# A change to a kernel

A Trainium2 kernel in raw Bass. Each change is traced through the code before it is run; then its result is given, and at the end why.

## The inputs

From the reference program:

~~~python
kernel_name = 'mk_macaron_d2_jaxref_r8_6435d7'
~~~

The reference program's inputs, by name, type and shape:

~~~text
L0_attn_x: float32 [8, 256, 128]
L0_attn_Wq: float32 [4, 128, 128]
L0_attn_bq: float32 [4, 128]
L0_attn_Wk: float32 [4, 128, 128]
L0_attn_bk: float32 [4, 128]
L0_attn_Wv: float32 [4, 128, 128]
L0_attn_bv: float32 [4, 128]
L0_attn_Wo: float32 [4, 128, 128]
L0_attn_bo: float32 [4, 128]
L0_attn_ln1_s: float32 [4, 128]
L0_attn_ln1_b: float32 [4, 128]
L0_attn_W1: float32 [4, 128, 512]
L0_attn_b1: float32 [4, 512]
L0_attn_W2: float32 [4, 512, 128]
L0_attn_b2: float32 [4, 128]
L0_attn_ln2_s: float32 [4, 128]
L0_attn_ln2_b: float32 [4, 128]
L0_ffn_router_w: float32 [8, 128]
L0_ffn_experts_bias: float32 [8]
L0_ffn_w1: float32 [8, 128, 256]
L0_ffn_w3: float32 [8, 128, 256]
L0_ffn_w2: float32 [8, 256, 128]
L0_ffn_sw1: float32 [1, 128, 256]
L0_ffn_sw3: float32 [1, 128, 256]
L0_ffn_sw2: float32 [1, 256, 128]
L1_attn_W_attn: float32 [128, 384]
L1_attn_b_attn: float32 [384]
L1_attn_W_proj: float32 [128, 128]
L1_attn_b_proj: float32 [128]
L1_ffn_gate_w: float32 [8, 128]
L1_ffn_w1: float32 [8, 128, 512]
L1_ffn_w2: float32 [8, 512, 128]
~~~

## The kernel

This version passes the check below. Parts that the changes do not touch are left out, as marked.

~~~python
from contextlib import ExitStack
import concourse.bass as bass
from concourse import mybir
F32 = mybir.dt.float32
# ... lines 5 to 10 stand in the diff
P = 128
SEQS, SEQ = 8, 256
TOK = SEQS * SEQ
TB = 512
NTB = TOK // TB
TILES = TOK // P
TPB = TB // P
SPB = TB // SEQ
EXP = 8
# ... lines 20 to 26 left out
NBLK = 4
HEADS, HD = 16, 8
HG = 4
EPS_OUT, EPS_IN, EPS_Z = 1e-5, 1e-6, 1e-6
NEG = -1e30
LAG0, RING0 = 4, 6
HALF1 = SEQS // 2
UNITS1 = EXP * FT // 2
LAG1, RING1 = 2, 4
ALL0 = NTB * UNITS0
# ... lines 37 to 45 left out
COL_RW = COL_BP + 1
COL_GW = COL_RW + EXP
NPAR = COL_GW + EXP
PARTS, ROW_MAX = 3, 24
# ... lines 50 to 57 stand in the diff
A0_VECTORS = ["min_k", "elu_k", "kk0", "kk1", "min_q", "elu_q", "qq", "dn0", "dn1", "vv0", "vv1", "t", "u", "V0", "V1",
# ... lines 59 to 63 left out
M0, S0, V0 = a0_count(A0_MATMULS, 2), a0_count(A0_SCALARS, 3), a0_count(A0_VECTORS, 4)
PERIODS = NTB * NBLK + 4
# ... lines 66 to 73 left out
        self.eng, self.sem, self.base, self.n = eng, sem, 0, 0
    def did(self, ins):
        self.n += 1
        ins.then_inc(self.sem, 1)
        return self.base + self.n
    def wait(self, mark=None):
        self.eng.wait_ge(self.sem, self.base + self.n if mark is None else mark)
# ... lines 81 to 90 left out
def f32(ap):
    return ap.bitcast(F32)
def macaron(nc, a, const, out):
    es = ExitStack()
    with es:
        def sem(name):
            return es.enter_context(nc.semaphore(name))
# ... lines 98 to 100 left out
        class Region:
            def __init__(self, at):
                self.at = at
            def __call__(self, name, shape, dt=F32):
                n = 2 if dt == BF16 else 4
                for s in shape[1:]:
                    n *= s
                t = nc.alloc_sbuf_tensor_at(name, shape, dt, offset=self.at)
                self.at += (n + 31) // 32 * 32
                assert self.at <= top + slab_bytes, (name, self.at - top)
                return t
        top = (top + 31) // 32 * 32
        sb = Region(top)
        xr = sb("xr", [P, TOK])
        z = sb("z", [P, TOK])
        yt_at = sb.at
        z_hi = sb("z_hi", [P, TOK], F32R)
        z_lo = sb("z_lo", [P, TOK], F32R)
        par = sb("par", [P, NPAR])
        ident = sb("ident", [P, P])
        centre = sb("centre", [P, P])
        mean_w = sb("mean_w", [P, P])
        ident_b = sb("ident_b", [P, P], BF16)
        bias_e = sb("bias_e", [P, EXP])
        iota_e = sb("iota_e", [P, EXP])
# ... lines 126 to 135 stand in the diff
        w0_raw = Region(sb.at)("w0_raw", [P, EXP + 1, W0])
        hid_at = sb.at
# ... lines 138 to 166 left out
        at = Region(h1.at)
# ... lines 168 to 204 left out
        aa = Region(h1_start)
# ... lines 206 to 211 left out
        bstm = aa("bstm", [P, 2, HG])
        stk = [aa("stk0", [P, 2, HG, TB], F32R), Region(oht_at)("stk1", [P, 2, HG, TB], F32R)]
# ... lines 214 to 219 stand in the diff
        mneg = aa("mneg", [P, 2, 2, 2, HEADS])
        mT = aa("mT", [2 * HEADS, TB], F32R)
# ... lines 222 to 227 left out
        ft_ = Region(max(fe.at, aa.at))
        wa_raw = ft_("wa_raw", [P, 4 * P])
        rope = ft_("rope", [P, HG * P + 3])
        ps = es.enter_context(nc.psum_tensor("ps", [P, 8, TB], F32))
        OUT0 = (4, 5, 6, 7)
        LG_BANK, CW_BANK = OUT0[0], OUT0[3]
        cw_dram = nc.dram_tensor("cw_spread", [EXP, TOK], F32, kind="Internal").ap()
        def unit0(n):
            if n < SHARED0:
                return n // HT0, 0, n % HT0
            tb, k = divmod(n - SHARED0, EXP * HT0)
            return tb, 1 + k // HT0, k % HT0
        def last0(tb):
# ... lines 241 to 247 stand in the diff
        XT_BANKS = (0, 1, 6, 7)
# ... lines 249 to 251 left out
        def blk(t, tb):
            return t[:, tb * TB:(tb + 1) * TB] if isinstance(tb, int) else t[:, bass.ds(tb * TB, TB)]
# ... lines 254 to 263 left out
        a0_vector = [sem(f"a0_vector{t}") for t in range(NTB)]
        ident_ready, const_ready = sem("ident_ready"), sem("const_ready")
# ... lines 266 to 268 left out
        ln_in = sem("ln_in")
# ... lines 270 to 276 stand in the diff
        lg_ready, e21_ready, e21_in = sem("lg_ready"), sem("e21_ready"), sem("e21_in")
# ... lines 278 to 288 left out
        xt_ps, xtf_done, xth_done, xt_done = sem("xt_ps"), sem("xtf_done"), sem("xth_done"), sem("xt_done")
        sc_ready, sub_done, sce_done, prb_ready = sem("sc_ready"), sem("sub_done"), sem("sce_done"), sem("prb_ready")
# ... lines 291 to 297 left out
        wqkT_done, wst_done, cmask_done, vaug_ready = sem("wqkT_done"), sem("wst_done"), sem("cmask_done"), sem("vaug_ready")
# ... lines 299 to 310 left out
        def _(sp):
# ... lines 312 to 396 left out
            for t in range(NTB):
                sp.wait_ge(out_copied, t + 1)
                sp.dma_start(of[t * TB:(t + 1) * TB, :].rearrange("(q p) d -> p q d", p=P),
                             z[:, t * TB:(t + 1) * TB].rearrange("p (q d) -> p q d", q=TPB)).then_inc(out_stored, 16)
            sp.wait_ge(out_stored, 16 * NTB)
# ... lines 402 to 432 stand in the diff
                    pe.wait_ge(z_ready, u0 + tb + 1)
                    for t in range(tb * TPB, (tb + 1) * TPB):
                        ins = pe.matmul(ps[:, LG_BANK, t * EXP:(t + 1) * EXP], z[:, t * P:(t + 1) * P],
                                        par[:, COL_RW:COL_RW + EXP], start=True, stop=True)
                    if tb == NTB - 1:
                        ins.then_inc(lg_ready, 1)
# ... lines 439 to 441 left out
                def up(n):
                    tb, e, j = unit0(n)
                    if n >= 2:
                        pe.wait_ge(prod_done, U + n - 1)
                    if call == 0 and j == 0 and (e > 0 or n == 0) and tb == 0:
                        if e <= 4:
                            pe.wait_ge(w0_split, e + 1)
                        else:
                            pe.wait_ge(w0_low, e - 4)
                    for b, c in ((0, 0), (2, H0)):
                        w = slice(c + j * P, c + (j + 1) * P)
                        ins = mm3(pe, ps[:, b + n % 2, :], w0_hi[:, e, w], w0_lo[:, e, w], blk(z_hi, tb), blk(z_lo, tb))
                    ins.then_inc(gu_ready, 1)
                def down(n):
                    tb, e, j = unit0(n)
                    pe.wait_ge(flo_done, U + n + 1)
                    if n == SHARED0 - HT0:
                        pe.wait_ge(cwT_ready, call + 1)
                    w = slice(2 * H0 + j * P, 2 * H0 + (j + 1) * P)
                    mm3(pe, ps[:, OUT0[tb], :], w0_hi[:, e, w], w0_lo[:, e, w], fh[:, n % RING0, :], fl[:, n % RING0, :],
# ... lines 462 to 477 stand in the diff
                def centred(t, bank, n, b):
                    if b < 0:
                        pe.wait_ge(a0_in, t + 1)
                        src = blk(xr, t)
                    else:
                        pe.wait_ge(a0_vector[t], V0(f"res{n}", b))
                        src = blk(res, t)
# ... lines 485 to 494 left out
                def up(t, bank, b, k):
                    pe.wait_ge(a0_vector[t], V0("z1", b))
                    pe.matmul(ps[:, bank, :], wb[:, b, (4 + k) * P:(5 + k) * P], blk(z, t),
                              start=True, stop=True).then_inc(a0_matmul[t], 1)
                def down(t, b, k):
                    pe.wait_ge(a0_scalar[t], S0(f"g{k}", b))
                    w = slice(4 * P + F1 + k * P, 4 * P + F1 + (k + 1) * P)
                    pe.matmul(ps[:, A0_WO, :], wb[:, b, w], hid[:, k, :],
                              start=(k == 0), stop=(k == FT - 1)).then_inc(a0_matmul[t], 1)
                for period in range(PERIODS):
# ... lines 505 to 510 left out
                    if rb:
# ... lines 512 to 514 left out
                        pe.wait_ge(a0_vector[tb], V0("z2", bb - 1))
                        qkv(tb, bb, 0)
                        qkv(tb, bb, 1)
                        if rc:
                            pe.wait_ge(a0_vector[rc[0]], V0("vv1", rc[1]))
                        qkv(tb, bb, 2)
                    if period > 0 and not rb:
                        pe.wait_ge(a0_vector[tp], V0("y2", bp - 1))
                    centred(ta, A0_XC2, 2, ba - 1)
                    if rd:
# ... lines 525 to 531 stand in the diff
                        up(td, A0_UP[0], bd, 0)
                        up(td, A0_UP[1], bd, 1)
                        if rb:
                            pe.wait_ge(a0_vector[tb], V0("elu_k", bb))
# ... lines 536 to 539 left out
                        if rc:
                            pe.wait_ge(a0_scalar[rc[0]], S0("gelu1", rc[1]))
                        down(td, bd, 0)
                        down(td, bd, 1)
                    if rc:
                        centred(rc[0], A0_XC1, 1, rc[1])
# ... lines 546 to 551 stand in the diff
                pe.wait_ge(wa_loaded, 16 * 3)
# ... lines 553 to 563 left out
            def ffn1(call, ln):
# ... lines 565 to 576 stand in the diff
                pe.wait_ge(prb_ready, call + 1)
# ... lines 578 to 582 left out
                for n, t in enumerate((gates, gidx_f)):
# ... lines 584 to 592 stand in the diff
                def gather(n):
                    pe.wait_ge(oh_done, n0 + n + 1)
                    pe.wait_ge(xt_done, NTB * call + n // SPB + 1)
                    if n < 2:
                        pe.wait_ge(xth_done, NTB * call + NTB)
# ... lines 598 to 604 left out
                def up(g):
# ... lines 606 to 680 left out
                scatter(HALF1 - 1)
                for n in range(HALF1, SEQS):
# ... lines 683 to 692 stand in the diff
                def project_in(tb, quad):
# ... lines 694 to 755 left out
                def turn(tb):
                    pe.wait_ge(yo_done, SPB * (tb + 1))
                    for q in range(TPB):
                        ins = pe.transpose(ps[:, 2, q * P:(q + 1) * P], yo[:, tb % 2, q, :], ident[:])
                    ins.then_inc(turn_ready, 1)
# ... lines 761 to 771 stand in the diff
                        if s % SPB == 0:
                            pe.wait_ge(vaug_done, tb + 1)
                            if tb >= 2:
                                pe.wait_ge(ln_in, u0 + NTB + tb - 1)
# ... lines 776 to 825 left out
                    if s % SPB == 1:
# ... lines 827 to 834 left out
                        if tb + 1 < NTB:
# ... lines 836 to 843 stand in the diff
                for q in range(TPB):
                    ins = pe.transpose(ps[:, XT_BANKS[t], q * P:(q + 1) * P], x_tok[:, t * TPB + q, :], ident[:])
# ... lines 846 to 864 stand in the diff
                for q in range(TPB):
                    ins = pe.transpose(ps[:, t, q * P:(q + 1) * P], xr[:, t * TB + q * P:t * TB + (q + 1) * P], ident[:])
                ins.then_inc(outT_ready, 1)
# ... lines 868 to 911 stand in the diff
                        act.wait_ge(prod_done, U + n - 1)
                    act.activation(fs[:, n % 2, :], ps[:, n % 2, :], ACT.Silu).then_inc(silu_done, 1)
                def high(n):
                    if n < SHARED0:
                        act.wait_ge(prod_done, U + n + 1)
                    else:
                        act.wait_ge(weighed, W + n - SHARED0 + 1)
                    if n >= RING0:
                        act.wait_ge(w2_done, U + n - RING0 + 1)
                    act.copy(fh[:, n % RING0, :], fp[:, n % RING0, :]).then_inc(fhi_done, 1)
                def weigh_two():
                    act.wait_ge(e21_in, call + 1)
                    act.activation(e21[:], e21[:], ACT.Tanh, scale=0.5).then_inc(e21_ready, 1)
                def weights():
                    act.wait_ge(cwT_ps, call + 1)
                    act.copy(cwT[:], ps[:, CW_BANK, 0:P]).then_inc(cwT_ready, 1)
                def split_high(e):
                    act.wait_ge(w0_loaded[2], 16 * W0_LOADS[2])
# ... lines 930 to 944 stand in the diff
                def square(t, bank, n, b):
                    act.wait_ge(a0_matmul[t], M0(f"xc{n}", b))
                    act.activation(ln_sq[:, t, :], ps[:, bank, :], ACT.Square).then_inc(a0_scalar[t], 1)
                def root(t, n, b):
                    act.wait_ge(a0_matmul[t], M0(f"var{n}", b))
                    which = 0 if b < 0 else 1
# ... lines 951 to 979 left out
                for period in range(PERIODS):
# ... lines 981 to 1002 left out
                    if rd:
                        for k in range(2, FT):
                            if ba > 0 and period > NTB - 1:
                                act.wait_ge(a0_matmul[ta], M0(f"down{k}", ba - 1))
                            hidden(*rd, k)
                    if rc:
# ... lines 1009 to 1014 stand in the diff
                act.activation(sce[:], sce[:], ACT.Exp).then_inc(sce_done, 1)
# ... lines 1016 to 1059 left out
                for g in range(2 * UNITS1):
# ... lines 1061 to 1067 left out
                    else:
                        if call == 0 and k == 3:
# ... lines 1070 to 1079 stand in the diff
                        act.wait_ge(qk_ready, tb * 2 * HG + k + 1)
                        if tb > 0 or k >= 2:
                            act.wait_ge(stk_done, tb * 2 * HG + k - 1)
                        act.activation(hm[:, k % 2, :], ps[:, k, :], ACT.Identity, scale=rope[:, HG * P + n:HG * P + n + 1],
                                       bias=bstm[:, n, hg:hg + 1]).then_inc(hm_done, 1)
# ... lines 1085 to 1092 left out
                def stacked(s):
                    act.wait_ge(o_ready, s + 1)
                    act.copy(ot[:].rearrange("p h t -> p (h t)"), ps[:, 4:6, :].rearrange("p g t -> p (g t)")).then_inc(ot_done, 1)
                def values(tb):
                    act.wait_ge(v_ready, tb + 1)
                    act.activation(vT[:], ps[:, 0, :], ACT.Identity, bias=par[:, COL_BA + 2:COL_BA + 3]).then_inc(vT_done, 1)
# ... lines 1099 to 1105 stand in the diff
                    if 0 <= s < SEQS:
# ... lines 1107 to 1117 left out
                    if s % SPB == 1:
                        if tb + 1 < NTB:
# ... lines 1120 to 1140 stand in the diff
                act.copy(z[:, t * TB:(t + 1) * TB], ps[:, t, :]).then_inc(out_copied, 1)
        @block.vector
        def _(dve):
            own = Steps(dve, dve_step)
            def halves(hi, lo, src):
# ... lines 1146 to 1169 stand in the diff
                full = [P, TILES, EXP]
# ... lines 1171 to 1179 left out
                def places(lo, hi):
                    for t in range(lo, hi):
                        own.did(dve.max_index(ix[:, t, :], mx[:, t, :], lg[:, t, :]))
# ... lines 1183 to 1197 left out
                def product(n):
                    f = fp[:, n % RING0, :]
                    dve.wait_ge(silu_done, U + n + 1)
                    if n >= RING0:
                        dve.wait_ge(flo_done, U + n - RING0 + 1)
                    dve.tensor_tensor(f, fs[:, n % 2, :], ps[:, 2 + n % 2, :], ALU.mult).then_inc(prod_done, 1)
# ... lines 1204 to 1209 left out
                def add(tb):
                    dve.wait_ge(w2_done, U + last0(tb) + 1)
                    dve.scalar_tensor_tensor(out=blk(xr, tb), in0=ps[:, OUT0[tb], :], scalar=0.5, in1=blk(xr, tb),
                                             op0=ALU.mult, op1=ALU.add).then_inc(out_done, 1)
# ... lines 1214 to 1228 stand in the diff
                    if call == 0 and n in W0_EARLY:
# ... lines 1230 to 1236 stand in the diff
                def normal1(t, b):
                    dve.wait_ge(a0_scalar[t], S0("exp1", b))
                    dve.tensor_tensor(blk(z, t), ps[:, A0_XC1, :], ln_rs[:, t, :], ALU.mult).then_inc(a0_vector[t], 1)
                    dve.wait_ge(a0_vector[t], V0("y1", b))
                    dve.tensor_scalar(blk(z, t), blk(z, t), column("ln1_s", b), column("ln1_b", b),
                                      ALU.mult, ALU.add).then_inc(a0_vector[t], 1)
                def refine(t, b):
                    which = 0 if b < 0 else 1
# ... lines 1245 to 1313 left out
                for period in range(PERIODS):
# ... lines 1315 to 1323 left out
                        features(*rb)
# ... lines 1325 to 1333 stand in the diff
                dve.wait_ge(sc_ready, call + 1)
                scores = ps[:, SC1, 0:TILES * EXP].rearrange("p (t e) -> p t e", e=EXP)
                own.did(dve.tensor_reduce(scm[:], scores, AX.X, ALU.max))
                own.wait()
# ... lines 1338 to 1405 left out
                def places(n):
                    if n >= 4:
                        dve.wait_ge(scat_ready, n0 + n - 3)
                    for q in range(TPB):
                        ins = dve.tensor_scalar(oht[:, n % 4, q, :], iota_t[:], icol[:, n, q:q + 1], None, ALU.is_equal)
                        if q < TPB - 1:
                            own.did(ins)
                    ins.then_inc(oht_done, 1)
                def add(tb):
                    dve.wait_ge(scat_ready, n0 + SPB * (tb + 1))
                    dve.tensor_tensor(blk(xr, tb), ps[:, Y1[tb % 2], :], blk(xr, tb), ALU.add).then_inc(ln_in, 1)
# ... lines 1417 to 1444 left out
                output(EXP + 6)
# ... lines 1446 to 1455 stand in the diff
                    own.did(dve.reciprocal(orec[:], o[:, :, :, HD]))
                    own.wait()
# ... lines 1458 to 1460 left out
                def low(tb):
                    dve.wait_ge(yoh_done, tb + 1)
                    dve.tensor_tensor(yoT_lo[:], ps[:, 2, :], f32(yoT_hi[:]), ALU.subtract).then_inc(yol_done, 1)
                def add(tb):
                    dve.wait_ge(proj_ready, tb + 1)
                    dve.scalar_tensor_tensor(out=blk(xr, tb), in0=ps[:, OUT_BANK[tb], :], scalar=par[:, COL_BP:COL_BP + 1], in1=blk(xr, tb),
                                             op0=ALU.add, op1=ALU.add).then_inc(ln_in, 1)
# ... lines 1468 to 1480 left out
                def maxima(s):
                    dve.wait_ge(max_done, 3 * s + 3)
                    src, hi = smax[:, s % 2].rearrange("p q g h -> p q (g h)"), f32(mneg_r[:, s % 2]).rearrange("p q g h -> p q (g h)")
# ... lines 1484 to 1488 left out
                    dve.scalar_tensor_tensor(out=mneg[:, s % 2, :, 1, :], in0=src, scalar=-1.0, in1=hi, op0=ALU.mult,
                                             op1=ALU.subtract).then_inc(mneg_done, 1)
                def values(tb):
                    dve.wait_ge(vt_ready, tb + 1)
# ... lines 1493 to 1498 stand in the diff
                    if s + 1 < SEQS:
# ... lines 1500 to 1508 left out
                    if s % SPB == 1:
                        if tb + 1 < NTB:
                            values(tb + 1)
# ... lines 1512 to 1519 stand in the diff
            dve.wait_ge(w0_loaded[0], 16 * W0_LOADS[0])
            halves(w0_hi[:, 0, :], w0_lo[:, 0, :], w0_raw[:, 0, :]).then_inc(w0_split, 1)
            dve.wait_ge(const_ready, 2)
            own.did(dve.tensor_reduce(m8[:], m88[:].rearrange("r n e -> r e n"), AX.X, ALU.add))
            own.wait()
            dve.wait_ge(par_ready, 1)
# ... lines 1526 to 1540 stand in the diff
            own = Steps(pool, pool_step)
            own.did(pool.memset(ident[:], 0.0))
            own.wait()
# ... lines 1544 to 1678 left out
~~~

## The check

Each version is built for the chip and then run in the instruction-level simulator with its race detector on. The run must end, and the outputs must be finite and agree with the reference within bounds. A version can fail by a data race, a semaphore race, a deadlock, NaN or inf, wrong values, a read of memory that it has not written, or a refusal by the build. The simulator fills memory that was never written with NaN and refuses most reads of bytes that still belong to an earlier tile. The race detector takes semaphore waits and drains, with what follows from them, as order. Queue order serves between TensorE's matmuls and transposes, except in the row-tile case below; on another engine it does not order a compute instruction's write after an earlier compute instruction's read, whatever the distance. It also counts as data races, when nothing orders them, two engines on one PSUM bank and 32-partition quadrant, reads included; two matmuls from different row tiles of one tiling mode into one bank and quadrant; and two Pool instructions in which different Q7 cores both read or both write the same 16 partitions, the cores being counted from each operand's start partition. A wait on an engine's compute instruction covers its earlier compute instructions. Most reads of SBUF or PSUM bytes last written under another tensor's name are refused, padding included.

## Change 1, to the kernel above

~~~diff
--- before.py
+++ after.py
@@ -5,6 +5,7 @@
 F32R = mybir.dt.float32r
 BF16 = mybir.dt.bfloat16
 U32 = mybir.dt.uint32
+I32 = mybir.dt.int32
 ALU = mybir.AluOpType
 ACT = mybir.ActivationFunctionType
 AX = mybir.AxisListType
@@ -50,8 +51,9 @@
 SCALE = float(HD) ** -0.5
 LN_FFN0, LN_FFN0B, LN_FFN1, LN_ATTN1, LN_FFN1B = range(5)
 HALVED = (LN_FFN0, LN_FFN0B, LN_ATTN1)
-BANK_XC, BANK_VAR = 4, 2
-LN, LN_EXP = "natural_log", "natural_log_exp_and_others"
+ROOT_SEED = 1597463007.0
+ROOT_STEPS = 3
+LN_EXP = "natural_log_exp_and_others"
 A0_MATMULS = ["k", "q", "v", "wo", "xc1", "var1", "up0", "up1", "up2", "up3", "down0", "down1", "down2", "down3", "xc2", "var2"]
 A0_SCALARS = ["exp_k", "exp_q", "ln_z", "exp_z", "gelu1", "gelu2", "sq1", "ln1", "exp1", "g0", "g1", "g2", "g3", "f",
               "sq2", "ln2", "exp2"]
@@ -126,10 +128,12 @@
         iota_p = sb("iota_p", [P, 2])
         iota_t = sb("iota_t", [P, SEQ])
         eps = sb("eps", [P, 3])
+        ln_v = sb("ln_v", [P, NTB, TPB])
+        ln_r = sb("ln_r", [P, NTB, TPB])
+        ln_t = sb("ln_t", [P, NTB, TPB])
         oht_at = sb.at
         ln_sq = sb("ln_sq", [P, NTB, TB])
         ln_rs = sb("ln_rs", [P, NTB, TB])
-        ln_y = ln_sq
         nsel = sb("nsel", [SEQS * EXP, SEQS, P], BF16)
         m8 = sb("m8", [SEQS * EXP, EXP])
         m88 = sb("m88", [SEQS * EXP, SEQS, EXP])
@@ -214,6 +218,7 @@
         hm = aa("hm", [P, 2, TB], F32R)
         vT = aa("vT", [P, TB])
         vaug = [aa("vaug0", [P, TPB, HEADS, 32]), Region(hid_at)("vaug1", [P, TPB, HEADS, 32])]
+        ln_sq_late = Region(aa.at)("ln_sq_late", [P, NTB, TB])
         ex = aa("ex", [P, SPB, 3, 4, TB])
         smax = aa("smax", [P, 2, 2, 4, HG])
         mneg_r = aa("mneg_r", [P, 2, 2, 4, HG], F32R)
@@ -241,7 +246,9 @@
             return SHARED0 + (tb + 1) * EXP * HT0 - 1
         LAST0 = [last0(tb) for tb in range(NTB)]
         H1, OUT1, X1, Y1 = (0, 1), (2, 3), (4, 5), (6, 7)
-        XT1, SC1, PT1, GI1 = (4, 5, 6, 7), 0, 1, 2
+        XT1, SC1, PT1, GI1 = (5, 6, 7, 0), 4, 1, 2
+        LN_BANK = {LN_FFN0: (4, 5, 6, 7), LN_FFN0B: (5, 5, 6, 7), LN_FFN1: OUT0, LN_ATTN1: (0, 1, 6, 7), LN_FFN1B: (0, 1, 3, 5)}
+        LN_SQ = {n: ln_sq_late if n == LN_ATTN1 else ln_sq for n in range(5)}
         def unit1(g):
             half, k = divmod(g, UNITS1)
             return half, k // 2, k % 2
@@ -270,7 +277,7 @@
         xc_ready, sq_ready = sem("xc_ready"), sem("sq_ready")
         var_ready, rs_ready = sem("var_ready"), sem("rs_ready")
         y_done = sem("y_done")
-        log_done = sem("log_done")
+        spread_ready = sem("spread_ready")
         zh_done = sem("zh_done")
         z_ready = sem("z_ready")
         w0_hi_ready, w0_split, w0_low = sem("w0_hi_ready"), sem("w0_split"), sem("w0_low")
@@ -402,31 +409,27 @@
         W0_LOADS, W0_EARLY, W0_LATE = (3, 4, 4), (4, 5, 6, 7), (6, 8, 10, 12)
         @block.tensor
         def _(pe):
-            def norm_parts(u0, src, busy=()):
-                def xc(tb):
-                    pe.wait_ge(ln_in, u0 + tb + 1)
-                    for t, what, value in busy:
-                        if t == tb:
-                            pe.wait_ge(what, value)
-                    pe.matmul(ps[:, BANK_XC + tb, :], centre[:], src(tb), start=True, stop=True).then_inc(xc_ready, 1)
-                def var(tb):
-                    pe.wait_ge(sq_ready, u0 + tb + 1)
-                    if tb >= 2:
-                        pe.wait_ge(log_done, u0 + tb - 1)
-                    pe.matmul(ps[:, BANK_VAR + tb % 2, :], mean_w[:], ln_sq[:, tb, :],
-                              start=True, stop=True).then_inc(var_ready, 1)
-                def rest(made=0):
-                    if made == 0:
-                        xc(0)
-                        made = 1
-                    for tb in range(made, NTB):
-                        xc(tb)
-                        var(tb - made)
-                    for tb in range(NTB - made, NTB):
-                        var(tb)
-                return xc, rest
-            def layer_norm(u0, src, busy=()):
-                norm_parts(u0, src, busy)[1]()
+            def ln_centre(n, tb):
+                pe.wait_ge(ln_in, NTB * n + tb + 1)
+                pe.matmul(ps[:, LN_BANK[n][tb], :], centre[:], blk(xr, tb), start=True, stop=True).then_inc(xc_ready, 1)
+            def ln_variance(n, tb):
+                pe.wait_ge(sq_ready, 2 * (NTB * n + tb + 1))
+                for q in range(TPB):
+                    ins = pe.matmul(ps[:, LN_BANK[n][tb], q:q + 1], LN_SQ[n][:, tb, q * P:(q + 1) * P], mean_w[:, 0:1], start=True, stop=True)
+                ins.then_inc(var_ready, 1)
+            def ln_spread(n, tb):
+                pe.wait_ge(rs_ready, NTB * n + tb + 1)
+                for q in range(TPB):
+                    ins = pe.matmul(ps[:, LN_BANK[n][tb], q * P:(q + 1) * P], ln_r[:, tb, q:q + 1].broadcast_to([P, P]), ident[:],
+                                    start=True, stop=True)
+                ins.then_inc(spread_ready, 1)
+            def scores(n, tb):
+                pe.wait_ge(z_ready, NTB * n + tb + 1)
+                for t in range(tb * TPB, (tb + 1) * TPB):
+                    ins = pe.matmul(ps[:, SC1, t * EXP:(t + 1) * EXP], z[:, t * P:(t + 1) * P],
+                                    par[:, COL_GW:COL_GW + EXP], start=True, stop=True)
+                if tb == NTB - 1:
+                    ins.then_inc(sc_ready, 1)
             def ffn0(call, ln):
                 u0, U = NTB * ln, call * ALL0
                 def logits(tb):
@@ -462,16 +465,37 @@
                         start=(e == 0 and j == 0), stop=(e == EXP and j == HT0 - 1)).then_inc(w2_done, 1)
                 logits(0)
                 up(0)
-                for tb in range(1, NTB):
-                    logits(tb)
-                for n in range(1, ALL0):
+                ln_centre(ln, NTB - 1)
+                logits(1)
+                up(1)
+                ln_variance(ln, NTB - 1)
+                logits(2)
+                up(2)
+                ln_spread(ln, NTB - 1)
+                up(3)
+                logits(3)
+                for n in range(4, ALL0):
                     up(n)
-                    if n >= LAG0:
-                        down(n - LAG0)
-                    if n == LAG0 + 1:
+                    down(n - LAG0)
+                    if n == LAG0 + 2:
                         weights()
+                    if call == 1:
+                        for tb in range(NTB - 1):
+                            if n == LAST0[tb] + 8:
+                                ln_centre(LN_FFN1, tb)
+                            if n == LAST0[tb] + 10:
+                                ln_variance(LN_FFN1, tb)
+                            if n == LAST0[tb] + 13:
+                                ln_spread(LN_FFN1, tb)
+                            if n == LAST0[tb] + 16:
+                                scores(LN_FFN1, tb)
                 for n in range(ALL0 - LAG0, ALL0):
                     down(n)
+                if call == 1:
+                    ln_centre(LN_FFN1, NTB - 1)
+                    ln_variance(LN_FFN1, NTB - 1)
+                    ln_spread(LN_FFN1, NTB - 1)
+                    scores(LN_FFN1, NTB - 1)
             def attn0():
                 pe.wait_ge(wb_loaded, 16 * (5 + NBLK))
                 pe.wait_ge(a0_in, NTB)
@@ -525,7 +549,19 @@
                         pe.wait_ge(a0_scalar[td], S0("ln1", bd))
                     elif period > 0:
                         pe.wait_ge(a0_vector[tp], V0("m2", bp - 1))
+                    if period == PERIODS - 1:
+                        ln_variance(LN_FFN0B, 1)
+                        ln_centre(LN_FFN0B, 2)
                     variance(ta, A0_VAR, 2, ba - 1)
+                    if period == PERIODS - 3:
+                        pe.wait_ge(a0_vector[rc[0]], V0("vv1", rc[1]))
+                        ln_centre(LN_FFN0B, 0)
+                    if period == PERIODS - 2:
+                        ln_spread(LN_FFN0B, 0)
+                    if period == PERIODS - 1:
+                        ln_spread(LN_FFN0B, 1)
+                        ln_variance(LN_FFN0B, 2)
+                        ln_spread(LN_FFN0B, 2)
                     if rc:
                         project(*rc)
                     if rd:
@@ -546,6 +582,11 @@
                     if rd:
                         down(td, bd, 2)
                         down(td, bd, 3)
+                    if period == PERIODS - 3:
+                        ln_variance(LN_FFN0B, 0)
+                    if period == PERIODS - 2:
+                        pe.wait_ge(y_done, NTB * HALVED.index(LN_FFN0B) + 1)
+                        ln_centre(LN_FFN0B, 1)
                 for t in range(NTB):
                     pe.wait_ge(a0_vector[t], V0("z2", NBLK - 1))
             def attn1_turn():
@@ -565,12 +606,6 @@
                 u0 = NTB * ln
                 n0, G0, E0 = call * SEQS, call * 2 * UNITS1, call * 2 * EXP
                 for tb in range(NTB):
-                    pe.wait_ge(z_ready, u0 + tb + 1)
-                    for t in range(tb * TPB, (tb + 1) * TPB):
-                        ins = pe.matmul(ps[:, SC1, t * EXP:(t + 1) * EXP], z[:, t * P:(t + 1) * P],
-                                        par[:, COL_GW:COL_GW + EXP], start=True, stop=True)
-                ins.then_inc(sc_ready, 1)
-                for tb in range(NTB):
                     for q in range(TPB):
                         ins = pe.transpose(ps[:, XT1[tb], q * P:(q + 1) * P], z[:, tb * TB + q * P:tb * TB + (q + 1) * P], ident[:])
                     ins.then_inc(xt_ps, 1)
@@ -584,9 +619,9 @@
                     ins = pe.transpose(ps[:, GI1, n * 64:(n + 1) * 64], t[:].rearrange("r d k -> r (d k)"), ident[0:64, 0:64])
                 ins.then_inc(gi_ps, 1)
                 def indices(n):
-                    if n < 2:
-                        pe.wait_ge(xth_done, NTB * call + n + 1)
-                    else:
+                    if n == 1:
+                        pe.wait_ge(xth_done, NTB * call + 1)
+                    elif n >= 2:
                         pe.wait_ge(oh_done, n0 + n - 1)
                     pe.matmul(ps[:, X1[n % 2], :], nsel[:, n, :], blockd[:].rearrange("r e k -> r (e k)"),
                               start=True, stop=True).then_inc(ib_ready, 1)
@@ -683,10 +718,21 @@
                     outputs(n)
                     if n > HALF1:
                         scatter(n - 1)
+                    if call == 0:
+                        if n == HALF1:
+                            ln_centre(LN_ATTN1, 0)
+                        if n == HALF1 + 1:
+                            ln_variance(LN_ATTN1, 0)
+                            ln_centre(LN_ATTN1, 1)
+                        if n == HALF1 + 2:
+                            ln_spread(LN_ATTN1, 0)
+                            ln_variance(LN_ATTN1, 1)
+                        if n == HALF1 + 3:
+                            ln_spread(LN_ATTN1, 1)
+                            ln_centre(LN_ATTN1, 2)
                 scatter(SEQS - 1)
             def attn1():
                 u0 = NTB * LN_ATTN1
-                layer_norm(u0, lambda tb: blk(xr, tb))
                 def part(s, n, g, hg, lo, width):
                     t0 = s % SPB * SEQ + lo
                     return stk[s // SPB % 2][32 * g:32 * g + 32, n, hg, t0:t0 + width]
@@ -761,11 +807,16 @@
                 def project_out(tb):
                     pe.wait_ge(yol_done, tb + 1)
                     mm3(pe, ps[:, OUT_BANK[tb], :], wvp_hi[:, 1, :], wvp_lo[:, 1, :], yoT_hi[:], yoT_lo[:]).then_inc(proj_ready, 1)
-                pe.wait_ge(cmask_done, 1)
-                pe.wait_ge(z_ready, u0 + 1)
+                ln_variance(LN_ATTN1, 2)
+                ln_centre(LN_ATTN1, 3)
+                ln_spread(LN_ATTN1, 2)
+                pe.wait_ge(z_ready, u0 + 2)
                 project_in(0, 0)
+                ln_variance(LN_ATTN1, 3)
+                ln_spread(LN_ATTN1, 3)
                 pe.wait_ge(z_ready, u0 + NTB)
                 project_in(0, 1)
+                pe.wait_ge(cmask_done, 1)
                 for s in range(-1, SEQS + 1):
                     tb = s // SPB
                     if 0 <= s < SEQS:
@@ -836,8 +887,25 @@
                             values_turned(tb + 1)
                         if tb >= 1:
                             project_out(tb - 1)
+                    if s == SEQS - 1:
+                        ln_centre(LN_FFN1B, 0)
+                        ln_centre(LN_FFN1B, 1)
+                        ln_variance(LN_FFN1B, 0)
+                        ln_variance(LN_FFN1B, 1)
+                ln_spread(LN_FFN1B, 0)
+                ln_spread(LN_FFN1B, 1)
+                ln_centre(LN_FFN1B, 2)
                 turn(NTB - 1)
+                ln_variance(LN_FFN1B, 2)
+                pe.wait_ge(z_ready, NTB * LN_FFN1B + 2)
                 project_out(NTB - 1)
+                ln_spread(LN_FFN1B, 2)
+                ln_centre(LN_FFN1B, 3)
+                ln_variance(LN_FFN1B, 3)
+                for tb in range(NTB - 1):
+                    scores(LN_FFN1B, tb)
+                ln_spread(LN_FFN1B, 3)
+                scores(LN_FFN1B, 3)
             pe.wait_ge(ident_ready, 1)
             for t in range(NTB):
                 pe.wait_ge(x_loaded[t], 16)
@@ -846,19 +914,24 @@
                 ins.then_inc(xT_ready, 1)
             pe.wait_ge(const_ready, 1)
             pe.wait_ge(centre_ready, 1)
-            layer_norm(NTB * LN_FFN0, lambda tb: blk(xr, tb))
+            ln_centre(LN_FFN0, 0)
+            ln_centre(LN_FFN0, 1)
+            ln_variance(LN_FFN0, 0)
+            ln_centre(LN_FFN0, 2)
+            ln_variance(LN_FFN0, 1)
+            ln_spread(LN_FFN0, 0)
+            ln_spread(LN_FFN0, 1)
+            ln_variance(LN_FFN0, 2)
+            ln_spread(LN_FFN0, 2)
             pe.wait_ge(par_loaded, 16 * (len(PAR_NAMES) + 6))
             pe.transpose(ps[:, XT_BANKS[0], 0:NPAR], prow[:], ident[0:NPAR, 0:NPAR])
             pe.matmul(ps[:, XT_BANKS[0], P:P + EXP], ones_row[:], be_row[:], start=True, stop=True).then_inc(par_ready, 1)
             pe.wait_ge(par_ready, 2)
             ffn0(0, LN_FFN0)
             attn0()
-            layer_norm(NTB * LN_FFN0B, lambda tb: blk(xr, tb))
             ffn0(1, LN_FFN0B)
-            layer_norm(NTB * LN_FFN1, lambda tb: blk(xr, tb))
             ffn1(0, LN_FFN1)
             attn1()
-            layer_norm(NTB * LN_FFN1B, lambda tb: blk(xr, tb))
             ffn1(1, LN_FFN1B)
             for t in range(NTB):
                 pe.wait_ge(ln_in, NTB * (LN_FFN1B + 1) + t + 1)
@@ -868,44 +941,17 @@
         @block.scalar
         def _(act):
             own = Steps(act, act_step)
-            def norm_parts(u0, which, halves=True):
-                def sq(tb):
-                    act.wait_ge(xc_ready, u0 + tb + 1)
-                    act.activation(ln_sq[:, tb, :], ps[:, BANK_XC + tb, :], ACT.Square).then_inc(sq_ready, 1)
-                def log(tb):
-                    act.wait_ge(var_ready, u0 + tb + 1)
-                    act.activation(ln_rs[:, tb, :], ps[:, BANK_VAR + tb % 2, :], ACT.Ln, bias=eps[:, which:which + 1]).then_inc(log_done, 1)
-                def exp(tb):
-                    act.activation(ln_rs[:, tb, :], ln_rs[:, tb, :], ACT.Exp, scale=-0.5).then_inc(rs_ready, 1)
-                def high(tb):
-                    act.wait_ge(y_done, NTB * HALVED.index(u0 // NTB) + tb + 1)
-                    act.copy(blk(z_hi, tb), blk(z, tb)).then_inc(zh_done, 1)
-                def rest(made=0, loaded=False):
-                    if not loaded:
-                        act.preload_act_table_set(LN)
-                    if made == 0:
-                        sq(0)
-                        made = 1
-                    for tb in range(made, NTB):
-                        sq(tb)
-                        log(tb - made)
-                    for tb in range(NTB - made, NTB):
-                        log(tb)
-                    act.preload_act_table_set(LN_EXP)
-                    act.wait_ge(log_done, u0 + NTB)
-                    exp(0)
-                    for tb in range(1, NTB):
-                        exp(tb)
-                        if halves:
-                            high(tb - 1)
-                    if halves:
-                        high(NTB - 1)
-                return sq, rest
-            def layer_norm(u0, which, loaded=False, halves=True):
-                norm_parts(u0, which, halves)[1](0, loaded)
+            def ln_square(n, tb):
+                act.wait_ge(xc_ready, NTB * n + tb + 1)
+                act.activation(LN_SQ[n][:, tb, :], ps[:, LN_BANK[n][tb], :], ACT.Square).then_inc(sq_ready, 1)
+                act.copy(blk(z, tb), ps[:, LN_BANK[n][tb], :]).then_inc(sq_ready, 1)
+            def ln_high(n, tb):
+                act.wait_ge(y_done, NTB * HALVED.index(n) + tb + 1)
+                act.copy(blk(z_hi, tb), blk(z, tb)).then_inc(zh_done, 1)
             def ffn0(call, ln):
                 U, W = call * ALL0, call * (ALL0 - SHARED0)
-                act.preload_act_table_set("silu_and_others")
+                if call == 1:
+                    act.preload_act_table_set("silu_and_others")
                 def gate(n):
                     act.wait_ge(gu_ready, U + n + 1)
                     if n >= 2:
@@ -930,15 +976,24 @@
                     act.copy(w0_hi[:, e, :], w0_raw[:, e, :]).then_inc(w0_hi_ready, 1)
                 for n in range(ALL0):
                     gate(n)
-                    if n == 1:
-                        weigh_two()
+                    if n == 0:
+                        ln_square(ln, NTB - 1)
+                        ln_high(ln, 2)
                     if n >= 1:
                         high(n - 1)
-                    if n == LAG0 + 1:
+                    if n == 3:
+                        ln_high(ln, NTB - 1)
+                        weigh_two()
+                    if n == LAG0 + 2:
                         weights()
+                    if call == 1 and n - 9 in LAST0[:NTB - 1]:
+                        ln_square(LN_FFN1, LAST0.index(n - 9))
                     if call == 0 and n in W0_LATE:
                         split_high(5 + W0_LATE.index(n))
                 high(ALL0 - 1)
+                if call == 1:
+                    act.preload_act_table_set(LN_EXP)
+                    ln_square(LN_FFN1, NTB - 1)
             def attn0():
                 def column(name, b):
                     return par[:, COL[name] * NBLK + b:COL[name] * NBLK + b + 1]
@@ -1009,6 +1064,13 @@
                         square(rc[0], A0_XC1, 1, rc[1])
                     if rd:
                         fed(*rd)
+                    if period == PERIODS - 3:
+                        ln_square(LN_FFN0B, 0)
+                    if period == PERIODS - 2:
+                        ln_high(LN_FFN0B, 0)
+                        ln_square(LN_FFN0B, 1)
+                ln_square(LN_FFN0B, 2)
+                ln_high(LN_FFN0B, 1)
             def ffn1(call, ln):
                 n0, G0 = call * SEQS, call * 2 * UNITS1
                 act.wait_ge(sub_done, call + 1)
@@ -1070,10 +1132,16 @@
                             attn1_high()
                         if k in (5, 8, 11, 14):
                             gated((k - 5) // 3)
+                if call == 0:
+                    act.preload_act_table_set(LN_EXP)
                 for n in range(HALF1, SEQS):
                     gated(n)
+                    if call == 0:
+                        if n < HALF1 + 2:
+                            ln_square(LN_ATTN1, n - HALF1)
+                        else:
+                            ln_high(LN_ATTN1, n - HALF1 - 2)
             def attn1():
-                layer_norm(NTB * LN_ATTN1, 0)
                 def stack(tb, quad):
                     for k in range(4 * quad, 4 * quad + 4):
                         hg, n = divmod(k, 2)
@@ -1099,7 +1167,11 @@
                 def turn(tb):
                     act.wait_ge(turn_ready, tb + 1)
                     act.copy(yoT_hi[:], ps[:, 2, :]).then_inc(yoh_done, 1)
+                ln_square(LN_ATTN1, 2)
+                ln_square(LN_ATTN1, 3)
+                ln_high(LN_ATTN1, 2)
                 stack(0, 0)
+                ln_high(LN_ATTN1, 3)
                 stack(0, 1)
                 for s in range(-1, SEQS + 1):
                     tb = s // SPB
@@ -1120,21 +1192,25 @@
                             values(tb + 1)
                         if tb >= 1:
                             turn(tb - 1)
+                    if s == SEQS - 1:
+                        ln_square(LN_FFN1B, 0)
+                        ln_square(LN_FFN1B, 1)
+                ln_square(LN_FFN1B, 2)
                 turn(NTB - 1)
-            act.preload_act_table_set(LN)
+                ln_square(LN_FFN1B, 3)
+            act.preload_act_table_set("silu_and_others")
             for t in range(NTB):
                 act.wait_ge(xT_ready, t + 1)
                 act.copy(xr[:, t * TB:(t + 1) * TB], ps[:, XT_BANKS[t], :]).then_inc(ln_in, 1)
-            act.wait_ge(const_ready, 1)
-            layer_norm(NTB * LN_FFN0, 0, True)
+            for tb in range(NTB - 1):
+                ln_square(LN_FFN0, tb)
+            ln_high(LN_FFN0, 0)
+            ln_high(LN_FFN0, 1)
             ffn0(0, LN_FFN0)
             attn0()
-            layer_norm(NTB * LN_FFN0B, 0)
             ffn0(1, LN_FFN0B)
-            layer_norm(NTB * LN_FFN1, 0, halves=False)
             ffn1(0, LN_FFN1)
             attn1()
-            layer_norm(NTB * LN_FFN1B, 0, halves=False)
             ffn1(1, LN_FFN1B)
             for t in range(NTB):
                 act.wait_ge(outT_ready, t + 1)
@@ -1146,24 +1222,32 @@
                 own.did(dve.tensor_copy(hi, src))
                 own.wait()
                 return dve.tensor_tensor(lo, src, f32(hi), ALU.subtract)
-            def layer_norm(u0):
-                def normal(tb):
-                    dve.wait_ge(rs_ready, u0 + tb + 1)
-                    dve.tensor_tensor(blk(z, tb), ps[:, BANK_XC + tb, :], ln_rs[:, tb, :], ALU.mult).then_inc(y_done, 1)
-                    dve.wait_ge(y_done, zh0 + tb + 1)
-                def low(tb):
-                    dve.wait_ge(zh_done, zh0 + tb + 1)
-                    dve.tensor_tensor(blk(z_lo, tb), blk(z, tb), f32(blk(z_hi, tb)), ALU.subtract).then_inc(z_ready, 1)
-                zh0 = NTB * HALVED.index(u0 // NTB)
-                for tb in range(NTB):
-                    normal(tb)
-                    if tb >= 1:
-                        low(tb - 1)
-                low(NTB - 1)
-            def layer_norm_whole(u0):
-                for tb in range(NTB):
-                    dve.wait_ge(rs_ready, u0 + tb + 1)
-                    dve.tensor_tensor(blk(z, tb), ps[:, BANK_XC + tb, :], ln_rs[:, tb, :], ALU.mult).then_inc(z_ready, 1)
+            def ln_root(n, first, last=None):
+                last = first if last is None else last
+                v, r, t = (x[:, first:last + 1, :] for x in (ln_v, ln_r, ln_t))
+                for tb in range(first, last + 1):
+                    dve.wait_ge(var_ready, NTB * n + tb + 1)
+                    own.did(dve.tensor_scalar(ln_v[:, tb, :], ps[:, LN_BANK[n][tb], 0:TPB], EPS_OUT, None, ALU.add))
+                own.wait()
+                own.did(dve.tensor_scalar(r.bitcast(I32), v.bitcast(I32), -0.5, ROOT_SEED, ALU.mult, ALU.add))
+                own.wait()
+                for step in range(ROOT_STEPS):
+                    own.did(dve.tensor_tensor(t, r, r, ALU.mult))
+                    own.wait()
+                    own.did(dve.scalar_tensor_tensor(out=t, in0=t, scalar=-0.5, in1=v, op0=ALU.mult, op1=ALU.mult))
+                    own.wait()
+                    ins = dve.scalar_tensor_tensor(out=r, in0=t, scalar=1.5, in1=r, op0=ALU.add, op1=ALU.mult)
+                    if step < ROOT_STEPS - 1:
+                        own.did(ins)
+                        own.wait()
+                ins.then_inc(rs_ready, last + 1 - first)
+            def ln_scale(n, tb):
+                done = y_done if n in HALVED else z_ready
+                dve.wait_ge(spread_ready, NTB * n + tb + 1)
+                dve.tensor_tensor(blk(z, tb), ps[:, LN_BANK[n][tb], :], blk(z, tb), ALU.mult).then_inc(done, 1)
+            def ln_low(n, tb):
+                dve.wait_ge(zh_done, NTB * HALVED.index(n) + tb + 1)
+                dve.tensor_tensor(blk(z_lo, tb), blk(z, tb), f32(blk(z_hi, tb)), ALU.subtract).then_inc(z_ready, 1)
             def ffn0(call, ln):
                 U, W = call * ALL0, call * (ALL0 - SHARED0)
                 out_done = a0_in if call == 0 else ln_in
@@ -1214,15 +1298,19 @@
                 def split(e):
                     dve.wait_ge(w0_loaded[1], 16 * W0_LOADS[1])
                     halves(w0_hi[:, e, :], w0_lo[:, e, :], w0_raw[:, e, :]).then_inc(w0_split, 1)
+                ln_low(ln, 2)
                 product(0)
+                ln_root(ln, NTB - 1)
+                product(1)
+                ln_scale(ln, NTB - 1)
+                product(2)
+                ln_low(ln, NTB - 1)
                 best()
-                product(1)
-                places(0, TILES // 2)
-                product(2)
-                places(TILES // 2, TILES)
                 product(3)
+                places(0, TILES)
+                product(4)
                 choose()
-                for n in range(4, ALL0):
+                for n in range(5, ALL0):
                     product(n)
                     if n >= SHARED0:
                         weigh(n)
@@ -1230,7 +1318,14 @@
                         split(1 + W0_EARLY.index(n))
                     if n - LAG0 - 2 in LAST0:
                         add(LAST0.index(n - LAG0 - 2))
+                    if call == 1 and n - 11 in LAST0[:NTB - 1]:
+                        ln_root(LN_FFN1, LAST0.index(n - 11))
+                    if call == 1 and n - 14 in LAST0[:NTB - 1]:
+                        ln_scale(LN_FFN1, LAST0.index(n - 14))
                 add(NTB - 1)
+                if call == 1:
+                    ln_root(LN_FFN1, NTB - 1)
+                    ln_scale(LN_FFN1, NTB - 1)
             def attn0():
                 def column(name, b):
                     return par[:, COL[name] * NBLK + b:COL[name] * NBLK + b + 1]
@@ -1325,9 +1420,20 @@
                     refine(ta, ba - 1)
                     if rc:
                         residual1(*rc)
+                    if period == PERIODS - 2:
+                        ln_scale(LN_FFN0B, 0)
                     normal2(ta, ba - 1)
                     if ba == NBLK:
                         finish(ta)
+                    if period == PERIODS - 3:
+                        ln_root(LN_FFN0B, 0)
+                    if period == PERIODS - 2:
+                        ln_low(LN_FFN0B, 0)
+                        ln_root(LN_FFN0B, 1)
+                ln_scale(LN_FFN0B, 1)
+                ln_root(LN_FFN0B, 2)
+                ln_low(LN_FFN0B, 1)
+                ln_scale(LN_FFN0B, 2)
             def ffn1(call, ln):
                 n0, G0, E0 = call * SEQS, call * 2 * UNITS1, call * 2 * EXP
                 full = [P, TILES, EXP]
@@ -1446,10 +1552,25 @@
                 places(6)
                 output(EXP + 7)
                 places(7)
-                for tb in range(1, NTB):
-                    add(tb)
+                add(1)
+                if call == 1:
+                    add(2)
+                    add(3)
+                    return
+                ln_root(LN_ATTN1, 0)
+                ln_root(LN_ATTN1, 1)
+                ln_scale(LN_ATTN1, 0)
+                add(2)
+                ln_scale(LN_ATTN1, 1)
+                ln_low(LN_ATTN1, 0)
+                add(3)
+                ln_root(LN_ATTN1, 2)
+                ln_low(LN_ATTN1, 1)
+                ln_scale(LN_ATTN1, 2)
+                ln_root(LN_ATTN1, 3)
+                ln_low(LN_ATTN1, 2)
+                ln_scale(LN_ATTN1, 3)
             def attn1():
-                layer_norm(NTB * LN_ATTN1)
                 def normalise(s):
                     dve.wait_ge(flip_ready, s + 1)
                     o = ps[:, 6:8, :].rearrange("p q (h d) -> p q h d", d=32)
@@ -1493,6 +1614,7 @@
                     dve.wait_ge(vaug_ready, 1)
                     dve.tensor_copy(vaug[tb % 2][:, :, :, 0:HD], ps[:, 1, :].rearrange("p (q h d) -> p q h d", h=HEADS, d=HD)).then_inc(vaug_done, 1)
                 stack(0, 0)
+                ln_low(LN_ATTN1, 3)
                 stack(0, 1)
                 for s in range(-1, SEQS + 1):
                     tb = s // SPB
@@ -1512,8 +1634,16 @@
                         if tb >= 1:
                             low(tb - 1)
                             add(tb - 1)
+                    if s == SEQS - 1:
+                        ln_root(LN_FFN1B, 0, 1)
+                        ln_scale(LN_FFN1B, 0)
+                        ln_scale(LN_FFN1B, 1)
+                ln_root(LN_FFN1B, 2)
                 low(NTB - 1)
                 add(NTB - 1)
+                ln_scale(LN_FFN1B, 2)
+                ln_root(LN_FFN1B, 3)
+                ln_scale(LN_FFN1B, 3)
             dve.wait_ge(ident_ready, 1)
             dve.tensor_scalar(centre[:], ident[:], -1.0 / P, None, ALU.add).then_inc(centre_ready, 1)
             own.did(dve.tensor_copy(ident_b[:], ident[:]))
@@ -1526,15 +1656,18 @@
             own.did(dve.tensor_copy(par[:], ps[:, XT_BANKS[0], 0:NPAR]))
             dve.tensor_copy(bias_e[:], ps[:, XT_BANKS[0], P:P + EXP]).then_inc(par_ready, 1)
             own.wait()
-            layer_norm(NTB * LN_FFN0)
+            ln_root(LN_FFN0, 0, 1)
+            ln_scale(LN_FFN0, 0)
+            ln_scale(LN_FFN0, 1)
+            ln_low(LN_FFN0, 0)
+            ln_root(LN_FFN0, 2)
+            ln_low(LN_FFN0, 1)
+            ln_scale(LN_FFN0, 2)
             ffn0(0, LN_FFN0)
             attn0()
-            layer_norm(NTB * LN_FFN0B)
             ffn0(1, LN_FFN0B)
-            layer_norm_whole(NTB * LN_FFN1)
             ffn1(0, LN_FFN1)
             attn1()
-            layer_norm_whole(NTB * LN_FFN1B)
             ffn1(1, LN_FFN1B)
         @block.gpsimd
         def _(pool):
~~~

### Trace

1. The hunks, in order.
- Constants: `I32`, `ROOT_SEED` and `ROOT_STEPS` in; `BANK_XC`, `BANK_VAR` and `LN` out.
- SBUF: `ln_v`, `ln_r`, `ln_t` (64 B each) added; `ln_sq_late` laid at `aa.at`, over `ex`.
- Banks: `XT1` becomes (5,6,7,0), `SC1` becomes 4; `LN_BANK` and `LN_SQ` are new.
- Semaphores: `log_done` out, `spread_ready` in; `sq_ready` now counts two per block.
- PE: `norm_parts` replaced by `ln_centre`, `ln_variance` and `ln_spread`, and the `SC1` matmuls at the head of ffn1 made into `scores`; their calls are spread over ffn0, attn0, ffn1 and attn1.
- PE ffn0: `logits` interleaved with `up(0..3)`; `weights()` moved from n=5 to n=6.
- ACT: Ln and Exp removed from these norms; `ln_square` and `ln_high` placed among other work.
- DVE: `ln_root` (Newton steps), `ln_scale`, `ln_low`; in ffn0 `best`, `places` and `choose` move later among the products.

2. Does the new norm arithmetic hold? `ln_variance` takes squares as stationary `[P, 128]` and `mean_w[:, 0:1]` as moving, so column q holds one variance per token. `ln_root` adds `EPS_OUT`, then computes -0.5·bits + 1597463007 on int32 views. The Trainium skill says integer operands are converted to FP32. Rounding to 24 bits disturbs only a seed that three Newton steps refine. The step r·(1.5 − 0.5·v·r²) matches `t = -0.5*t*v` and `(t+1.5)*r`. `ln_spread` uses r broadcast over columns against `ident`, giving r[n] in every row. That closes.

3. Is xc lost when variance and spread overwrite its bank? ACT squares the bank, then copies it to `z`, each adding one to `sq_ready`. `pe.wait_ge(sq_ready, 2 * (NTB * n + tb + 1))` needs both; for n=0, tb=0 it is 2. Spread waits `rs_ready`, which follows the DVE read of the variances. `ln_root(n, 0, 1)` adds 2 to `rs_ready` on its last instruction, serving waits for 1 and 2. That closes.

4. LN_FFN0 start. Bank 6 for block 2 was XT bank 6 for t=2; `ln_centre` waits `ln_in` 3, sent by that ACT copy. Block 3 uses bank 7, the XT bank of t=3, and waits `ln_in` 4. Removing ACT's `const_ready` wait leaves no constant operand in `ln_square`.

5. ffn0 prologue on PE: `logits(0)`, `up(0)`, `ln_centre(3)`, `logits(1)`, `up(1)`, `ln_variance(3)`, `logits(2)`, `up(2)`, `ln_spread(3)`, `up(3)`, `logits(3)`, then `up(4)`, `down(0)`. DVE: `ln_low(2)`, `product(0)`, `ln_root(3)`, `product(1)`, `ln_scale(3)`, `product(2)`, `ln_low(3)`, `best()`, `product(3)`. Deadlock? `up(2)` needs product(0) and `up(3)` product(1). `ln_high(3)` on ACT comes after `gate(3)`, which needs `up(3)` and product(1). `ln_low(3)` follows and frees `logits(3)`. No cycle.

6. Who reads the logits in `LG_BANK` = 4, and when? The last logits matmul raises `lg_ready` after `logits(3)`, which waits `z_ready` u0+4, sent by `ln_low(3)`. GpSimd and DMA cannot reach PSUM, as the Trainium skill states. The ACT helpers of ffn0 read gate banks or `CW_BANK`. So DVE reads bank 4. Every DVE call able to read the complete logits (`best`, `places`, `choose`) stands after `product(2)`. The body of `best()` is left out, but its place in the queue is printed.

7. What next writes bank 4? `down(0)`: `unit0(0)` gives tb=0, e=0, j=0, and the output is `ps[:, OUT0[0], :]`, bank 4, with `start=True`, all 512 columns. Its wait is `pe.wait_ge(flo_done, U + 1)`. Ahead of it, `up(4)` waits `prod_done >= U + 3`, product(2). The earlier waits in the prologue ask for no later DVE instruction: `logits(3)` needs `ln_low(3)`, still before `best()`.

8. Does `flo_done` 1 carry the missing order? It follows `fhi_done` for unit 0. ACT issues `high(0)` in its n=1 trip, waiting only `prod_done` U+1; ring slot 0 is fresh. The lower-half producer is in left-out lines, so a hidden wait there on logits results cannot be excluded. The printed chain carries product(0) only. Nothing printed makes `down(0)` wait for `best()`.

9. Was this order present before? The old DVE order was `product(0)`, `best()`, `product(1)`, ..., and `up(4)` waited product(2), covering `best()`. The new order puts `best()` after product(2); `down(0)` still comes right after `up(4)`. The first PE wait that covers `best()` is in `up(5)`, for product(3), one unit late. `CW_BANK` has its own guard, `if n == SHARED0 - HT0: pe.wait_ge(cwT_ready, ...)`; bank 4 has none. Issue timing probably lets the short read finish during `up(4)`, but that is not order.

10. `weights()` at n=6: `up(6)` waits product(4), which precedes `choose()`. Bank 7 was last read by `ln_scale(3)`, before product(2), so the write is ordered.

11. LN_FFN1 inside ffn0(1): for tb=0 the centre into bank 4 is at `LAST0[0] + 8`, waiting `ln_in` from `add(0)`, which read that bank. `scores` needs `z_ready` after `ln_scale` reads it. Later scores reuse bank 4 in disjoint columns. XT1 banks 5, 6, 7 come after all four `z_ready` waits; bank 0 after the last silu, through the last down. These close.

12. LN_ATTN1 in ffn1(0): n=4 centre 0; n=5 variance 0, centre 1; n=6 spread 0, variance 1; n=7 spread 1, centre 2. DVE root 0, root 1, scale 0, add(2), scale 1 meet these. `add(2)` needs scatter(5), issued at n=6. `project_in(0, 0)` waits `z_ready` u0+2 before replacing banks 0 and 1. No cycle appears. Whether `ln_sq_late` and early `z_hi` writes touch live ffn1 buffers depends on left-out layouts.

13. LN_FFN1B squares write `ln_sq` over `stk1` at s=7. ACT waits `xc_ready`, raised by a PE matmul queued behind the printed part of the s=7 work; full coverage rests on left-out lines.

14. Weighing: the earliest fault is in ffn0(0). The DVE read of logits in bank 4 and the matmul of `down(0)` into the same bank and quadrants are unordered by any printed wait. Values may still be right, but the detector counts this as a data race. The reservation is the unseen lower-half producer behind `flo_done`. The forecast is a data race.

Verdict before the run: it fails with a data race (chance of passing: 27 in 100).

### Result

The version deadlocked.

~~~text
DeadlockException: Deadlock detected!
simulate(): machine quiescent with 56 timeline(s) still parked — deadlock:
  core 0 I-10289: parked on SemWait { wait: SyncWait { sync_type: semaphore, id: 160, ant_name: Some("fhi_done"), wait_mode: sem_ge_imm, wait_value: Some(1), wait_reg: None }, receive_overhead_ns: 35 }
  core 0 I-194: parked on SemWait { wait: SyncWait { sync_type: semaphore, id: 151, ant_name: Some("cwT_ready"), wait_mode: sem_ge_imm, wait_value: Some(1), wait_reg: None }, receive_overhead_ns: 0 }
  core 0 I-493: parked on SemWait { wait: SyncWait { sync_type: semaphore, id: 138, ant_name: Some("rs_ready"), wait_mode: sem_ge_imm, wait_value: Some(1), wait_reg: None }, receive_overhead_ns: 29 }
[cut]
~~~

## Trying a fix

In the list, which is cut, `rs_ready` 1 fits PE in `ln_spread(LN_FFN0, 0)`. DVE raises it in `ln_root(LN_FFN0, 0, 1)`, but first passes `dve.wait_ge(par_ready, 1)`, which PE raises only after its three spreads: a cycle set off by `ln_spread` before the `par` transpose. `fhi_done` and `cwT_ready` are likely downstream. The parameter transpose must precede the spreads; after `ln_variance(LN_FFN0, 1)` it follows the `ln_in` wait that frees bank 0, and DVE stays untouched. A second fault waits: `range(5, ALL0)` skips n=4 of `W0_EARLY`, so `split(1)` never runs; `up` for e=1 passes its wait for 2 on the count of `split(2)` and reads the never written `w0_hi[:, 1, :]`, and `w0_split` stops at 4, while `up` for e=4 waits for 5. Calling it after `choose()` restores it. Steps 7 to 9 rightly leave `down(0)` unordered after `best()`; `product(3)`, count U+4, supplies the order.

~~~diff
--- before.py
+++ after.py
@@ -459,4 +459,6 @@
                     tb, e, j = unit0(n)
                     pe.wait_ge(flo_done, U + n + 1)
+                    if n == 0:
+                        pe.wait_ge(prod_done, U + 4)
                     if n == SHARED0 - HT0:
                         pe.wait_ge(cwT_ready, call + 1)
@@ -920,11 +922,11 @@
             ln_centre(LN_FFN0, 2)
             ln_variance(LN_FFN0, 1)
+            pe.wait_ge(par_loaded, 16 * (len(PAR_NAMES) + 6))
+            pe.transpose(ps[:, XT_BANKS[0], 0:NPAR], prow[:], ident[0:NPAR, 0:NPAR])
+            pe.matmul(ps[:, XT_BANKS[0], P:P + EXP], ones_row[:], be_row[:], start=True, stop=True).then_inc(par_ready, 1)
             ln_spread(LN_FFN0, 0)
             ln_spread(LN_FFN0, 1)
             ln_variance(LN_FFN0, 2)
             ln_spread(LN_FFN0, 2)
-            pe.wait_ge(par_loaded, 16 * (len(PAR_NAMES) + 6))
-            pe.transpose(ps[:, XT_BANKS[0], 0:NPAR], prow[:], ident[0:NPAR, 0:NPAR])
-            pe.matmul(ps[:, XT_BANKS[0], P:P + EXP], ones_row[:], be_row[:], start=True, stop=True).then_inc(par_ready, 1)
             pe.wait_ge(par_ready, 2)
             ffn0(0, LN_FFN0)
@@ -1311,4 +1313,6 @@
                 product(4)
                 choose()
+                if call == 0:
+                    split(1)
                 for n in range(5, ALL0):
                     product(n)
~~~

DVE now gets `par_ready` 1 before PE asks for `rs_ready`, so the opening norm can run. `split(1)` brings `w0_split` back to five increments. `product(3)` needs only `up(3)`, `gate(3)` and a finished `best()`, so the new wait in `down(0)` closes no cycle. The risk is in the left-out lines: bank use late in attention, the overlay of `ln_sq_late`, and other races that this early deadlock hid. Chance of passing: 66 in 100.

The patched version deadlocked.

~~~text
DeadlockException: Deadlock detected!
simulate(): machine quiescent with 40 timeline(s) still parked — deadlock:
  core 0 I-10551: parked on SemWait { wait: SyncWait { sync_type: semaphore, id: 121, ant_name: Some("a0_scalar3"), wait_mode: sem_ge_imm, wait_value: Some(71), wait_reg: None }, receive_overhead_ns: 35 }
  core 0 I-10553: parked on DeviceAcquire { device: Engine { engine: Pool, component: WAIT_STAGE }, role: OTHER, parts: DeviceParts { mask: 65535, mode: 0 } }
  core 0 I-10555: parked on DeviceAcquire { device: Engine { engine: Pool, component: WAIT_STAGE }, role: OTHER, parts: DeviceParts { mask: 65535, mode: 0 } }
  core 0 I-10557: parked on DeviceAcquire { device: Engine { engine: Pool, component: WAIT_STAGE }, role: OTHER, parts: DeviceParts { mask: 65535, mode: 0 } }
[cut]
~~~

### A second try, on top of the first

The first try's faults are gone: the run now reaches the end of attn0, where another deadlock shows. The list is cut; its first line, likely Pool's, waits for `a0_scalar3` 71 = 3 + 17·4, the `exp2` of the last block of t=3. That needs `variance(ta, A0_VAR, 2, ba - 1)` of the last period. In period `PERIODS - 2` DVE ends with `ln_root(LN_FFN0B, 1)`, while its `ln_variance` stands in the next period, behind `centred(ta, A0_XC2, 2, ba - 1)`, which waits for DVE's `res2`. No residual call follows `finish(ta)` in the period, so DVE likely makes that `res2` only in the last period, behind the parked root: a cycle set off by the late variance. It must be issued before `centred`, right after `ln_centre(LN_FFN0B, 1)`.

~~~diff
--- before.py
+++ after.py
@@ -553,5 +553,4 @@
                         pe.wait_ge(a0_vector[tp], V0("m2", bp - 1))
                     if period == PERIODS - 1:
-                        ln_variance(LN_FFN0B, 1)
                         ln_centre(LN_FFN0B, 2)
                     variance(ta, A0_VAR, 2, ba - 1)
@@ -590,4 +589,5 @@
                         pe.wait_ge(y_done, NTB * HALVED.index(LN_FFN0B) + 1)
                         ln_centre(LN_FFN0B, 1)
+                        ln_variance(LN_FFN0B, 1)
                 for t in range(NTB):
                     pe.wait_ge(a0_vector[t], V0("z2", NBLK - 1))
~~~

At the end of period `PERIODS - 2` the moved variance needs only `ln_square(LN_FFN0B, 1)`, which ACT issues there after a centre already in PE's queue. DVE then passes its root and reaches the last period. The order of `var_ready` counts is unchanged and bank 5 already holds that block. The placement of `res2` is inferred, and bank sharing, `ln_sq_late` and the attn1 tail, never reached so far, may still hide a fault. Chance of passing: 62 in 100.

The patched version passed the check.

The run confirms that both reported deadlocks are gone; it was not on a chip. The patch cures them, giving up PE's spreads before the parameter transpose and a little overlap at `down(0)`. No run tested `split(1)` or the `prod_done` wait alone, and no message named that race. Both uses of "must" are too strong: moving DVE's `ln_root` would also break either cycle. The second cause guessed where left-out lines make `res2`.

## Why change 1 failed

The deciding rule comes from the code: a queue stops at an unmet wait, so no wait may stand ahead of the work that its own increment depends on. In the passing kernel the tensor engine's norm waited only on `ln_in`, `sq_ready` and `log_done`. At start-up all three came from ACT, and none from the vector queue. A chip would hang too; the Trainium skill's page on hangs names unsatisfiable waits as a cause.

The same rule decides the end of attn0, where the norm used to start only after the last period. In `split(1)` the rule is one of counts: a wait for at least a count is never met if all the increments ever made add up to less, and a wait for a smaller count can be met by a later split's increment, here ahead of a read of the never written `w0_hi[:, 1, :]`.

The trace in hindsight. Step 4 fell short. What it states about banks and constants is true, but it looked at the LN_FFN0 start only on the tensor and ACT queues and never ran the vector queue there. Step 3 had closed the `rs_ready` wait without asking whether `ln_root` was reachable while `ln_spread` waited. The printed places of `par_ready` in both queues were enough to show it.

No step compared `range(5, ALL0)` with `W0_EARLY`, whose first entry is 4, and none walked the last periods of attn0. There the printed hunks put `ln_root(LN_FFN0B, 1)` one period before its `ln_variance`; the place of `res2` is in left-out lines.

Step 14 wrongly ranked the bank 4 race as the earliest fault, because the start-up cycle stops the kernel before `ffn0(0, LN_FFN0)` begins on the tensor queue. Steps 7 to 9 count the printed waits correctly. No run tested that place without the added wait, so the race is neither confirmed nor refuted; the patched version orders `down(0)` after `best()`.

To carry over. When a norm's computation moves to another engine or is spread among other work, walk every engine's queue to the first increment of each new semaphore, at start-up and at each place where a stage overlaps a loop's last periods, and check that no wait ahead of it needs work queued behind the new waiter. When a loop's start is raised, check the index lists its body tests against.
